# A change to a kernel

A Trainium2 kernel in Tile for eight cores. Each change is traced through the code before it is run; then its result is given, and at the end why.

## The inputs

From the reference program:

~~~python
kernel_name = 'mk_vit_tower_d1_tok_img256_r4_9e0397'
~~~

The reference program's inputs, by name, type and shape, before any split over the cores:

~~~text
x: bfloat16 [64, 128, 64, 3]
L0_tok_ln0_g: bfloat16 [192]
L0_tok_ln0_b: bfloat16 [192]
L0_tok_ln1_g: bfloat16 [128]
L0_tok_ln1_b: bfloat16 [128]
L0_tok_conv1_w: bfloat16 [128, 128, 5, 3]
L0_tok_conv1_b: bfloat16 [128]
L0_tok_conv2_w: bfloat16 [128, 128, 5, 2]
L0_tok_conv2_b: bfloat16 [128]
L0_tok_conv3_w: bfloat16 [256, 128, 5, 2]
L0_tok_conv3_b: bfloat16 [256]
L0_tok_out_w: bfloat16 [128, 64]
L0_tok_out_b: bfloat16 [64]
L0_attn_wqv_w: bfloat16 [1536, 64]
L0_attn_wqv_b: bfloat16 [1536]
L0_attn_wk: bfloat16 [8, 64]
L0_attn_fanin_w: bfloat16 [64, 64]
L0_attn_fanin_b: bfloat16 [64]
L0_ffn_router_w: bfloat16 [32, 64]
L0_ffn_router_b: bfloat16 [32]
L0_ffn_W1: bfloat16 [32, 64, 16]
L0_ffn_b1: bfloat16 [32, 16]
L0_ffn_W2: bfloat16 [32, 16, 64]
L0_ffn_b2: bfloat16 [32, 64]
~~~

## The kernel

This version passes the check below. Parts that the changes do not touch are left out, as marked.

~~~python
from contextlib import ExitStack
from concourse import mybir
import concourse.bass as bass
A = mybir.AluOpType
F = mybir.ActivationFunctionType
ET_ = mybir.EngineType
BF = mybir.dt.bfloat16
F32 = mybir.dt.float32
U32 = mybir.dt.uint32
NB = 8
NH = 8
EPS = 1e-5
TINY = 1e-12
BIG = 1e30
PARTS = [[0, 1, 2, 3, 4, 5, 6], [7]]
DMA_T = (0, 1, 2, 3, 4, 5)
COLD = 27000
FAST = 2
POOL_Z = 2
WARM = 7
URGENT = 0.9
POOL_LAST = 46
WIN = 16
GROUPS = [[0], [1], [2, 3], [4, 5], [6, 7]]
def input_shard_spec():
    return {"x": (("core_a", "core_b", "hbm"), None, None, None)}
class Op:
    __slots__ = ("engs", "cost", "fn", "deps", "prio", "acq", "rel", "lat", "eng", "start", "end", "slot", "seq", "users", "left", "res", "flex")
class Sched:
    def __init__(self):
        self.ops = []
        self.wr = {}
        self.rd = {}
        self.readers = {}
        self.prio = 0
        self.slots = {}
    def pool(self, name, n):
        self.slots[name] = n
    def add(self, eng, cost, fn, r=(), w=(), acq=None, rel=None, lat=200, prio=None, at=None, res=0, flex=False):
        o = Op()
        o.engs = eng if isinstance(eng, dict) else {eng: cost}
        o.cost, o.fn, o.acq, o.rel, o.lat = cost, fn, acq, rel or (), lat
        o.prio = self.prio if prio is None else prio
        o.eng = o.start = o.end = o.slot = None
        o.seq = len(self.ops)
        o.res = res
        o.flex = flex
        deps = set()
        for k in r:
            deps.update(self.wr.get(k, ()))
        for k in w:
            deps.update(self.wr.get(k, ()))
            deps.update(self.rd.get(k, ()))
        for tl in o.rel:
            for d in self.readers.setdefault(tl, []):
                if self.ops[d].engs.keys() != o.engs.keys():
                    deps.add(d)
            self.readers[tl].append(o.seq)
        if at is not None:
            o.start = at
        o.deps = deps
        for k in w:
            self.wr[k] = [o.seq]
            self.rd[k] = []
        for k in r:
            self.rd.setdefault(k, []).append(o.seq)
        self.ops.append(o)
        return o
    def join(self, key, keys):
        self.wr[key] = [d for k in keys for d in self.wr[k]]
        self.rd.setdefault(key, [])
    def run(self):
        ops = self.ops
# ... lines 74 to 82 left out
        def release_op(o):
            t = 0.0
            for d in o.deps:
                p = ops[d]
                same = p.eng in o.engs and len(o.engs) == 1
                t = max(t, p.end + (p.lat if not same else (0 if p.eng == "P" else 120)))
            rt[o.seq] = t
            for e in o.engs:
                ready[e].append(o)
# ... lines 92 to 113 left out
        while n_todo:
# ... lines 115 to 168 left out
            for tl in o.rel:
                tiles_left[tl] -= 1
                tl.last = max(getattr(tl, "last", 0.0), o.end + o.lat)
                if tiles_left[tl] == 0:
                    pk, i = holder[tl]
                    held[pk][i] = False
                    free_at[pk][i] = tl.last
            for u in o.users:
                u.left -= 1
                if u.left == 0:
                    release_op(u)
            n_todo -= 1
            done.append(o)
        done.sort(key=lambda o: (o.start, o.seq))
        return done
def c_act(n, psum=False, ptr=0):
    return ((61 if psum else 112) + 112 * ptr + n) / 1.2
def c_dve(n, psum=False, ptr=0, acc=1):
    return ((62 if psum else 66) + 58 * ptr + n / acc) / 0.96
def c_pe(n, k=1):
    return max(26.0, n / 1.95 + 2.5) * k
def c_tt(n):
    return 140 + 2.11 * n
class Lazy:
    def __init__(self, pool, shape, dt, name):
        self.pool, self.shape, self.dt, self.name, self.t = pool, shape, dt, name, None
        self.slot = None
    def __call__(self):
        if self.t is None:
            nm = self.name if self.slot is None else f"{self.slot[0]}{self.slot[1]}"
            self.t = self.pool.tile(self.shape, self.dt, name=nm)
        return self.t
def kernel(tc, ins, outs):
    nc = tc.nc
    out = outs[0][:]
    ins = {k: v[:] for k, v in ins.items()}
    V, S_, G, PE = nc.vector, nc.scalar, nc.gpsimd, nc.tensor
    with ExitStack() as st:
        cst = st.enter_context(tc.sbuf_pool(name="cst", bufs=1))
        dpool = st.enter_context(tc.sbuf_pool(name="dpool", bufs=1))
        psw = st.enter_context(tc.psum_pool(name="psw", bufs=1))
        sc = Sched()
        sc.pool("w", 4)
# ... lines 212 to 216 left out
        def sb(shape, dt=F32, name="t"):
            uid[0] += 1
            return cst.tile(shape, dt, name=f"{name}_{uid[0]}")
        ring = {}
        def rsb(shape, dt, name, i):
            if (name, i) not in ring:
                ring[name, i] = sb(shape, dt, name)
            return ring[name, i]
        def ps(shape, dt=F32):
            return Lazy(psw, shape, dt, "w")
        def load(key, at):
            o = sc.add({"L": 0}, 0, None, w=[key], at=at)
            return o
        S_.preload_act_table_set("exp_and_others")
        x_sb = sb([128, NB, 192], BF, "x")
        c1w = sb([128, 128, 15], BF, "c1w")
        c2w = sb([128, 128, 10], BF, "c2w")
        c3w = sb([128, 2, 128, 10], BF, "c3w")
        gb = sb([128, 4, 192], BF, "gb")
        cb = sb([128, 1], BF, "cb")
        cb2 = sb([128, 3], BF, "cb2")
        outw = sb([128, 64], BF, "outw")
        ob_bc = sb([128, 64], BF, "ob_bc")
        gcol = sb([128, 2], BF, "gcol")
        wqe = sb([128, 12, 65], BF, "wqe")
        wkc = sb([128, 4], BF, "wkc")
        wkT = sb([128, 8], BF, "wkT")
        misc = sb([128, 128], BF, "misc")
        WV = sb([65, 1024], BF, "WV")
        WQ = sb([65, NH, 2, 64], BF, "WQ")
        FW = sb([65, 96], BF, "FW")
        W1 = sb([128, 512], BF, "W1")
        W2 = sb([128, 4, 64], BF, "W2")
        B2 = sb([128, 64], BF, "B2")
        xr = ins["x"].rearrange("b t j d -> t b (j d)")
        nc.sync.dma_start(out=x_sb[:, 0:1], in_=xr[:, 0:1])
        nc.scalar.dma_start(out=c1w[:], in_=ins["L0_tok_conv1_w"].rearrange("o i h w -> o i (h w)"))
        def bcast(i, nm):
            src = ins["L0_tok_" + nm]
            nc.sync.dma_start(out=gb[:, i, 0:src.shape[0]], in_=src.partition_broadcast(128))
        bcast(0, "ln0_g")
        bcast(1, "ln0_b")
        nc.sync.dma_start(out=cb[:, 0:1], in_=ins["L0_tok_conv1_b"].unsqueeze(1))
        nc.scalar.dma_start(out=c2w[:], in_=ins["L0_tok_conv2_w"].rearrange("o i h w -> o i (h w)"))
        bcast(2, "ln1_g")
        bcast(3, "ln1_b")
        nc.sync.dma_start(out=cb2[:, 0:1], in_=ins["L0_tok_conv2_b"].unsqueeze(1))
        nc.sync.dma_start(out=cb2[:, 1:3], in_=ins["L0_tok_conv3_b"].rearrange("(a p) -> p a", p=128))
        nc.sync.dma_start(out=x_sb[:, 1:NB], in_=xr[:, 1:NB])
        nc.scalar.dma_start(out=c3w[:], in_=ins["L0_tok_conv3_w"].rearrange("(a o) i h w -> o a i (h w)", o=128))
        nc.sync.dma_start(out=wqe[:, :, 0:64], in_=ins["L0_attn_wqv_w"].rearrange("(c p) d -> p c d", p=128))
        nc.sync.dma_start(out=wqe[:, :, 64], in_=ins["L0_attn_wqv_b"].rearrange("(c p) -> p c", p=128))
        wkf = ins["L0_attn_wk"]
        nc.sync.dma_start(out=wkc[:], in_=wkf.flatten().rearrange("(c p) -> p c", p=128))
        nc.sync.dma_start(out=wkT[0:64], in_=wkf.rearrange("h w -> w h"))
        nc.sync.dma_start(out=wkT[64:128], in_=wkf.rearrange("h w -> w h"))
        nc.sync.dma_start(out=outw[:], in_=ins["L0_tok_out_w"])
        nc.sync.dma_start(out=ob_bc[:], in_=ins["L0_tok_out_b"].partition_broadcast(128))
        nc.sync.dma_start(out=gcol[:, 0:1], in_=ins["L0_tok_ln1_g"].unsqueeze(1))
        nc.sync.dma_start(out=gcol[:, 1:2], in_=ins["L0_tok_ln1_b"].unsqueeze(1))
        G.memset(misc[:], 0.0)
        G.memset(W1[:], 0.0)
        G.memset(B2[:], 0.0)
        nc.sync.dma_start(out=misc[0:64, 0:64], in_=ins["L0_attn_fanin_w"])
        nc.sync.dma_start(out=misc[64:96, 0:64], in_=ins["L0_ffn_router_w"])
        nc.sync.dma_start(out=misc[0:64, 64:65], in_=ins["L0_attn_fanin_b"].unsqueeze(1))
        nc.sync.dma_start(out=misc[64:96, 64:65], in_=ins["L0_ffn_router_b"].unsqueeze(1))
        nc.sync.dma_start(out=W1[0:64, :].rearrange("d (e h) -> d e h", h=16), in_=ins["L0_ffn_W1"].rearrange("e d h -> d e h"))
        nc.sync.dma_start(out=W1[64:65, :], in_=ins["L0_ffn_b1"].flatten().unsqueeze(0))
        nc.sync.dma_start(out=W2[:], in_=ins["L0_ffn_W2"].rearrange("e h d -> (e h) d").rearrange("(c p) d -> p c d", p=128))
        nc.sync.dma_start(out=B2[96:128, :], in_=ins["L0_ffn_b2"])
        for key, at in (("x0", 2400), ("gb0", 5650), ("c1w", 4150), ("cb", 6000), ("c2w", 5750), ("gb1", 6600), ("cb2", 7200), ("x", 9300),
                        ("c3w", 10570), ("wqe", 12500), ("wkc", 12800), ("wkT", 13300), ("outw", 14000), ("misc", 16000), ("ffn", 18000)):
            load(key, at)
        ident = sb([128, 128], BF, "ident")
        rot = sb([128, 128], BF, "rot")
        one4 = sb([65, 4], BF, "one4")
        iota = sb([128, 32], F32, "iota")
        mkt = sb([128, 512], BF, "mkt")
        cbf = sb([128, 4], F32, "cbf")
        gcf = sb([128, 2], F32, "gcf")
        xin1 = [sb([128, len(g), 68, 3], BF, "xin1") for g in GROUPS]
        xin2 = [sb([128, len(g), 68, 3], BF, "xin2") for g in GROUPS]
        xin3 = [sb([128, len(g), 68, 2], BF, "xin3") for g in GROUPS]
        XZ = [sb([128, 192], BF, "XZ") for _ in range(NB)]
        XT1 = [sb([65, 128], BF, "XT1") for _ in range(NB)]
        ZT = [sb([128, 128], BF, "ZT") for _ in range(NB)]
        ZZ = [sb([128, 128], BF, "ZZ") for _ in range(2)]
        X5 = [sb([128, 128], BF, "X5") for _ in range(2)]
        XO = [sb([128, 128], BF, "XO") for _ in range(NB)]
        OH = [sb([128, 128], BF, "OH") for _ in range(NB)]
        VF = [sb([128, NH, 65], BF, "VF") for _ in range(NB)]
        OUT = [sb([128, len(p), 64], BF, "OUT") for p in PARTS]
        EVERY = [sb([128, 8, len(p) * 64], BF, "EVERY") for p in PARTS]
        V.memset(one4[:], 0.0)
        V.memset(one4[64:65], 1.0)
        mhalf = sb([128, 1], F32, "mhalf")
        V.memset(mhalf[:], -0.5)
        G.memset(ident[:], 0.0)
        G.affine_select(out=ident[:], in_=ident[:], compare_op=A.not_equal, fill=1.0, base=0,
                        pattern=[[-1, 128]], channel_multiplier=1)
        load("ident", 1500)
        zero = sb([128, 512], BF, "zero")
        V.memset(zero[:], 0.0)
        load("zero", 700)
        wp = ps([128, 512])
        def warm():
            for _ in range(WARM):
                PE.matmul(wp()[:], zero[:, 0:128], zero[:], start=True, stop=True)
        sc.add("P", WARM * 427 / 1.55, warm, r=["zero"], w=[wp], acq=("w", wp), rel=[wp], prio=-2)
        def pads(g):
            for t in (xin1, xin2, xin3):
                G.memset(t[g][:, :, 0:2], 0.0)
                G.memset(t[g][:, :, 66:68], 0.0)
        pads(0)
        P_SETUP, = (0,)
        sc.prio = P_SETUP
        def setup_pool():
            G.tensor_copy(rot[:, 0:64], ident[:, 64:128])
            G.tensor_copy(rot[:, 64:128], ident[:, 0:64])
            for t in XZ[0:1]:
                G.memset(t[:], 0.0)
            for t in XT1[0:1]:
                G.memset(t[64:65], 1.0)
            for t in VF[0:1]:
                G.memset(t[:, :, 64:65], 1.0)
        sc.add("G", 900, setup_pool, r=["ident"], w=["setup0"])
        def setup(key, ops, prio, r=()):
            ks = []
            for i, (c, f) in enumerate(ops):
                sc.add("G", c, f, r=r, w=[(key, i)], prio=prio)
                ks.append((key, i))
            sc.join(key, ks)
        def ms(t, n, v):
            return (60 + 0.5 * n, lambda: G.memset(t, v))
        ops = []
        for g in range(1, len(GROUPS)):
            ops.append((500, lambda g=g: pads(g)))
        ops += [ms(t[:], 192, 0.0) for t in XZ[1:]]
        ops += [ms(t[64:65], 128, 1.0) for t in XT1[1:] + ZT]
        ops += [ms(t[:, :, 64:65], 8, 1.0) for t in VF[1:]]
        ops += [ms(t[:], 128, 0.0) for t in X5]
        ops += [(300, lambda t=t: (G.memset(t[:], 0.0), G.memset(t[:, 64:65], 1.0))) for t in ZZ]
        setup("setup1", ops, 2.5)
        ops = []
        for t in XO:
            ops += [(400, lambda t=t: (G.memset(t[64:96], 0.0), G.memset(t[64:65], 1.0)))]
        ops += [ms(t[:], 128, 0.0) for t in OH]
        ops.append((100, lambda: G.iota(iota[:], pattern=[[1, 32]], base=0, channel_multiplier=0, allow_small_or_imprecise_dtypes=True)))
        def mask():
            G.affine_select(out=mkt[:].rearrange("q (e h) -> q e h", h=16), in_=mkt[:].rearrange("q (e h) -> q e h", h=16),
                            compare_op=A.is_equal, fill=-BIG, base=-96, pattern=[[-1, 32], [0, 16]], channel_multiplier=1)
        sc.add("G", 250, lambda: G.memset(mkt[:], 0.0), w=["mk0"], prio=15)
        sc.add("G", 650, mask, r=["mk0"], w=["mk1"], prio=15)
        sc.add("G", 700, lambda: G.tensor_copy(W1[96:128, :], mkt[96:128, :]), r=["mk1", "ffn"], w=["mk2"], prio=15)
        setup("setup2", ops, 15, r=["mk2"])
        sc.add("A", 100, lambda: S_.copy(cbf[:, 0:1], cb[:]), r=["cb"], w=["cbf"])
        sc.add("A", 100, lambda: S_.copy(cbf[:, 1:4], cb2[:]), r=["cb2"], w=["cbf2"])
        sc.add("A", 100, lambda: S_.copy(gcf[:], gcol[:]), r=["outw"], w=["gcf"])
        def stats(srcs, key_r, n):
            m = len(srcs)
            mv = sb([128, m, 2], F32, "mv")
            s6 = sb([128, m, 6], F32, "s6")
            lg = sb([128, m], F32, "lg")
            r = sb([128, m], F32, "r")
            uid[0] += 1
            k = ("ln", uid[0])
            for i, s in enumerate(srcs):
                sc.add("V", c_dve(n), lambda i=i, s=s: V.bn_stats(s6[:, i], s), r=key_r, w=[(k, "s", i)], res=1 if i == 0 else 0)
            for i in range(m):
                sc.add("V", 75, lambda i=i: V.bn_aggr(mv[:, i], s6[:, i]), r=[(k, "s", i)], w=[(k, "m", i)])
            sc.add("V", 70, lambda: V.tensor_scalar(lg[:], mv[:, :, 1], EPS, None, op0=A.add), r=[(k, "m", i) for i in range(m)], w=[(k, "l")])
            sc.add("G", 345 + 160 * m, lambda: G.tensor_tensor(r[:], lg[:], mhalf[:].to_broadcast([128, m]), op=A.pow), r=[(k, "l")], w=[(k, "r")], res=-1)
            return mv, r, [(k, "m", i) for i in range(m)] + [(k, "r")]
        lnc = [0]
        def ln_apply(fast, dst, srcs, key_r, mv, r, kst, gi, n, key_w, extra=()):
            m = len(srcs)
            lnc[0] = (lnc[0] + 1) % 6
            tmp = rsb([128, 2, 192], F32, "lnt", lnc[0])[:, 0:m, 0:n]
            kt = ("lnt", lnc[0])
            rr = list(key_r) + kst + [f"gb{gi // 2}"] + list(extra)
            rr0 = [k for k in rr if k not in kst[-1:]]
            if fast:
                for b in range(m):
                    sc.add("V", c_dve(n, ptr=1), lambda b=b: V.scalar_tensor_tensor(tmp[:, b], srcs[b], mv[:, b, 0:1], gb[:, gi, 0:n], op0=A.subtract, op1=A.mult), r=rr0, w=[(kt, b)])
                    sc.add("V", c_dve(n, ptr=1), lambda b=b: V.scalar_tensor_tensor(dst[:, b], tmp[:, b], r[:, b:b + 1], gb[:, gi + 1, 0:n], op0=A.mult, op1=A.add), r=rr + [(kt, b)], w=[(key_w, b)])
            else:
                for b in range(m):
                    sc.add("G", 5.0 * n + 50, lambda b=b: G.tensor_scalar(tmp[:, b], srcs[b], mv[:, b, 0:1], r[:, b:b + 1], op0=A.subtract, op1=A.mult), r=rr, w=[(kt, b)])
                sc.add("G", c_tt(m * n), lambda: G.tensor_tensor(tmp, tmp, gb[:, gi, 0:n].unsqueeze(1).to_broadcast([128, m, n]), op=A.mult), r=[f"gb{gi // 2}"], w=[(kt, b) for b in range(m)])
                sc.add("G", c_tt(m * n), lambda: G.tensor_tensor(dst, tmp, gb[:, gi + 1, 0:n].unsqueeze(1).to_broadcast([128, m, n]), op=A.add), r=[(kt, b) for b in range(m)] + list(extra), w=[(key_w, b) for b in range(m)])
            return [(key_w, b) for b in range(m)]
        def conv_wT(name, views, key, prio):
            k = len(views)
            wt = sb([128, k, 128], BF, name)
            keys = []
            for g in range(0, k, 4):
                m = min(4, k - g)
                p = ps([128, 4, 128], BF)
                def tr(g=g, m=m, p=p):
                    for i in range(m):
                        PE.transpose(p()[:, i], views[g + i], ident[:])
                sc.add("P", c_pe(128, m), tr, r=[key, "ident"], w=[p], acq=("w", p), prio=prio)
                e = "VA"[(g // 4) % 2]
                cp = V.tensor_copy if e == "V" else S_.copy
                sc.add(e, c_dve(m * 128, True, acc=2) if e == "V" else c_act(m * 128, True), lambda g=g, m=m, p=p, cp=cp: cp(wt[:, g:g + m], p()[:, 0:m]), r=[p], w=[(name, g)], rel=[p], prio=prio)
                keys.append((name, g))
            return wt, keys
        zxs = {}
        W = {}
        def conv(g):
            bs = GROUPS[g]
            m = len(bs)
            fast = g <= FAST
            ext = ["setup1"] if g else []
            xk = "x0" if g == 0 else "x"
            srcs = [x_sb[:, b] for b in bs]
            mv, r, kst = stats(srcs, [xk], 192)
            kx = ln_apply(fast, xin1[g][:, :, 2:66].rearrange("p b j w -> p b (j w)"), srcs, [xk], mv, r, kst, 0, 192, ("xin1", g), ext)
            if g == 0:
                W["c1"] = conv_wT("c1T", [c1w[:, :, k] for k in range(15)], "c1w", -1)
                W["c2"] = conv_wT("c2T", [c2w[:, :, k] for k in range(10)], "c2w", 1)
                W["c3"] = conv_wT("c3T", [c3w[:, h, :, k] for h in range(2) for k in range(10)], "c3w", 2)
            c1T, k1 = W["c1"]
            p = ps([128, m, 64, 3])
            order = [(dj, 1) for dj in range(5)] + [(dj, dw) for dj in range(5) for dw in (0, 2)]
            step = 15 if g == 0 else 5 if m == 1 else 3
            for c in range(0, 15, step):
                def mm(c=c, p=p):
                    for n in range(c, c + step):
                        dj, dw = order[n]
                        o0, o1 = max(0, 1 - dw), min(3, 4 - dw)
                        PE.matmul(p()[:, :, :, o0:o1], c1T[:, dj * 3 + dw], xin1[g][:, :, dj:dj + 64, o0 + dw - 1:o1 + dw - 1],
                                  start=(n == 0), stop=(n == 14), skip_group_check=True)
                sc.add("P", c_pe(m * (192 if c < 5 and step < 15 else 140), step), mm, r=kx + k1 + ext, w=[p], acq=("w", p) if c == 0 else None)
            h = sb([128, m, 192], F32, "h1")
            kh = ("h1", g)
            sc.add("A", c_act(m * 192, True, 1), lambda p=p, h=h: S_.activation(h[:], p()[:].rearrange("p b j w -> p b (j w)"), F.Relu, bias=cbf[:, 0:1], scale=1.0), r=[p, "cbf"], w=[kh], rel=[p])
# ... lines 455 to 460 left out
                def mm(c=c, p=p):
                    for n in range(c, c + 2):
                        dj, dw = n // 2, n % 2
                        PE.matmul(p()[:], c2T[:, n], xin2[g][:, :, dj:dj + 64, dw:dw + 2], start=(n == 0), stop=(n == 9))
# ... lines 465 to 475 left out
                def mm(hf=hf, p=p):
                    for n in range(10):
                        dj, dw = n // 2, n % 2
                        PE.matmul(p()[:, hf], c3T[:, hf * 10 + n], xin3[g][:, :, dj:dj + 64, dw], start=(n == 0), stop=(n == 9))
# ... lines 480 to 489 left out
                    sc.add("V", c_dve(128, ptr=1, acc=2), lambda b=b, z=z, s=srcs, mv=mv: V.tensor_scalar(z[:, b], s[b], mv[:, b, 0:1], None, op0=A.subtract), r=kh + kst[:1], w=[("z3", g, b)])
# ... lines 491 to 494 left out
            def tr(pt=pt, z=z):
                for b in range(m):
                    PE.transpose(pt()[:, b], z[:, b], ident[:])
# ... lines 498 to 501 left out
            def mm(p=p, zT=zT):
                for b in range(m):
                    PE.matmul(p()[:, b], zT[:, b], W["outwg"][:], start=True, stop=True)
# ... lines 505 to 507 left out
                sc.add("V", c_dve(64, True, ptr=1), lambda p=p, h0=h0, r=r: V.scalar_tensor_tensor(h0[:, 0], p()[:, 0], r[:, 0:1], W["OB"][:], op0=A.mult, op1=A.add), r=[p, "OB"] + kst, w=[("h0", g)], rel=[p])
            else:
                sc.add("V", c_dve(m * 64, True), lambda p=p, h0=h0: V.tensor_tensor(h0[:], p()[:], W["OB"][:].unsqueeze(1).to_broadcast([128, m, 64]), op=A.add), r=[p, "OB"], w=[("h0", g)], rel=[p])
# ... lines 511 to 516 left out
                sc.add("G", 280, lambda i=i, b=b, h0=h0, hx=hx: G.tensor_tensor(hx[:], h0[:, i], XZ[b][:, 64:128], op=A.add), r=[("h0", g), ("xz", b)], w=[("hx", b)], prio=sc.prio + 0.5)
                zxs[b] = hx
        def safe(dst, src, shape, key_r, key_w):
            t1, t2 = sb(shape, F32, "sf"), sb(shape, F32, "sf")
            def f1():
                V.tensor_scalar(t1[:], src, -TINY, None, op0=A.is_gt)
                V.tensor_scalar(t2[:], src, TINY, None, op0=A.is_lt)
            sc.add("V", 150, f1, r=key_r, w=[(key_w, 1)])
            sc.add("V", 75, lambda: V.tensor_tensor(t1[:], t1[:], t2[:], op=A.mult), r=[(key_w, 1)], w=[(key_w, 2)])
            sc.add("V", 80, lambda: V.scalar_tensor_tensor(dst, t1[:], 3 * TINY, src, op0=A.mult, op1=A.add), r=[(key_w, 2)], w=[key_w])
        def attn_consts():
# ... lines 528 to 532 left out
            sc.add("V", c_dve(260), lambda: V.tensor_tensor(wqs[:], wqe[:, 0:4], rw[:].unsqueeze(2).to_broadcast([128, 4, 65]), op=A.mult), r=["rw", "wqe"], w=["wqs"])
            pq, pv = ps([65, 4, 128], BF), ps([65, 4, 128], BF)
            for p, src, kr in ((pq, wqs, "wqs"), (pv, wqe[:, 4:8], "wqe")):
                def tr(p=p, src=src):
                    for c in range(4):
                        PE.transpose(p()[:, c], src[:, c], ident[:])
                sc.add("P", c_pe(128, 4), tr, r=[kr], w=[p], acq=("w", p))
            for d in range(2):
                sc.add("A" if d == 0 else "V", c_act(512, True) if d == 0 else c_dve(512, True, acc=2), lambda d=d: (S_.copy if d == 0 else V.tensor_copy)(WQ[:, :, d, :], pq()[:].rearrange("p c (a w) -> p (c a) w", a=2)), r=[pq], w=[("WQ", d)], rel=[pq])
# ... lines 542 to 546 left out
            WKM = sb([128, 2, NH, 2, 2 * WIN - 1], BF, "WKM")
            C3 = sb([128, NH, 128], BF, "C3")
            nq = sb([128, 8], F32, "nq")
            def f():
                V.memset(WKM[:], 0.0)
                V.memset(C3[64:128], 0.0)
            sc.add("V", 1580, f, w=["wkm0"])
            def f():
                for th in range(2):
                    sl = slice(th * 64, th * 64 + 64)
                    V.tensor_copy(WKM[sl, 0, :, th, WIN - 1], awk[sl])
                    V.tensor_scalar(WKM[sl, 1, :, th, WIN - 1], awk[sl], 0.5, None, op0=A.mult)
                V.tensor_scalar(nq[:], awk[:], -0.5, None, op0=A.mult)
# ... lines 560 to 562 left out
        def proj_consts():
            outwg = sb([128, 64], BF, "outwg")
            b1c = sb([128, 128], BF, "b1c")
            OB = sb([128, 64], F32, "OB")
            W["outwg"], W["OB"] = outwg, OB
            sc.add("V", 140, lambda: V.tensor_scalar(outwg[:], outw[:], gcf[:, 0:1], None, op0=A.mult), r=["outw", "gcf"], w=["outwg"])
            sc.add("V", 140, lambda: V.tensor_copy(b1c[:], gcol[:, 1:2].to_broadcast([128, 128])), r=["outw"], w=["b1c"])
            p = ps([128, 64])
            sc.add("P", c_pe(64), lambda: PE.matmul(p()[:], b1c[:], outw[:], start=True, stop=True), r=["b1c"], w=[p], acq=("w", p))
            sc.add("V", 135, lambda: V.tensor_tensor(OB[:], p()[:], ob_bc[:], op=A.add), r=[p], w=["OB"], rel=[p])
        def late_consts():
            p = ps([128, 8, 128], BF)
            def tr():
                for c in range(4):
                    PE.transpose(p()[0:65, c], wqe[:, 8 + c], ident[:])
                PE.transpose(p()[:, 4], misc[:], ident[:])
            sc.add("P", c_pe(128, 5), tr, r=["wqe", "misc"], w=[p], acq=("w", p))
            sc.add("A", c_act(512, True), lambda: S_.copy(WV[:, 512:1024].rearrange("p (c w) -> p c w", w=128), p()[0:65, 0:4]), r=[p], w=["WVb"], rel=[p])
            def f():
                V.tensor_copy(FW[:], p()[0:65, 4, 0:96])
            sc.add("V", 140, f, r=[p], w=["FW0"], rel=[p])
            sc.add("V", 100, lambda: V.tensor_scalar(FW[0:64, 0:64], FW[0:64, 0:64], 0.5, None, op0=A.mult), r=["FW0"], w=["FW"])
        qs, xTs = {}, {}
        def pre(b):
            su = "setup0" if b == 0 else "setup1"
            p = ps([128, 128])
            def f(p=p):
                PE.matmul(p()[:], XZ[b][:, 64:192], ident[:], start=True, stop=False)
                PE.matmul(p()[:], XZ[b][:, 0:128], rot[:], start=False, stop=True)
# ... lines 592 to 595 left out
                sc.add("V", 130, lambda: V.tensor_copy(XT1[b][0:64], xT[0:64].rearrange("p a t -> p (a t)")), r=[("xT", b), su], w=[("XT1", b)])
            else:
                sc.add("G", 350, lambda: G.tensor_copy(XT1[b][0:64], xT[0:64].rearrange("p a t -> p (a t)")), r=[("xT", b), su], w=[("XT1", b)])
            q = sb([128, NH, 128], BF, "q")
            for g in range(2):
                p = ps([128, 4, 128])
                def f(g=g, p=p):
                    for h in range(4):
                        PE.matmul(p()[:, h], WQ[:, g * 4 + h].rearrange("p a w -> p (a w)"), XT1[b][:], start=True, stop=True)
                sc.add("P", c_pe(128, 4), f, r=[("XT1", b), ("WQ", 0), ("WQ", 1)], w=[p], acq=("w", p))
                sc.add("A", c_act(512, True), lambda g=g, p=p: S_.copy(q[:, g * 4:g * 4 + 4], p()[:]), r=[p], w=[("q", b, g)], rel=[p])
            p2 = ps([128, 512])
            sc.add("P", c_pe(512), lambda: PE.matmul(p2()[:], XT1[b][:], WV[:, 0:512], start=True, stop=True), r=[("XT1", b), "WVf"], w=[p2], acq=("w", p2), prio=sc.prio + 1)
            sc.add("A", c_act(512, True), lambda: S_.copy(VF[b][:, :, 0:64], p2()[:].rearrange("p (h w) -> p h w", w=64)), r=[p2, su], w=[("VF", b)], rel=[p2], prio=sc.prio + 1)
            p3 = ps([128, 512])
            vb = sb([128, 512], BF, "vb")
            sc.add("P", c_pe(512), lambda: PE.matmul(p3()[:], XT1[b][:], WV[:, 512:1024], start=True, stop=True), r=[("XT1", b), "WVb"], w=[p3], acq=("w", p3), prio=sc.prio + 1)
            sc.add("A", c_act(512, True), lambda: S_.copy(vb[:], p3()[:]), r=[p3], w=[("vb", b)], rel=[p3], prio=sc.prio + 1)
            qs[b], xTs[b] = (q, vb), xT
        Ss = {}
        def l1(b):
            q, xT = qs[b][0], xTs[b]
            S = Lazy(psw, [128, NH, 2, 64], F32, "S")
# ... lines 619 to 622 left out
            def nmax():
                return sum(D.slot[0] != "DA" for D in units)
            for g in range(2):
                def init(g=g):
                    n = nmax()
                    for h in range(4 * g, 4 * g + 4):
                        PE.matmul(S()[:, h, :, 0:n], q[:, h], W["C3"][:, h, 0:2 * n].rearrange("p (a t) -> p a t", a=2), start=(h % 4 == 0), stop=False, skip_group_check=True)
                        PE.matmul(S()[:, h, :, 0:n], W["C3"][:, h], xT[:, :, 0:n], start=False, stop=False, skip_group_check=True)
                sc.add("P", c_pe(96, 8), init, r=kq + ["WKM"], w=[S], acq=("S", S) if g == 0 else None)
            for n in range(64):
                D = Lazy(dpool, [128, NH, 128], BF, "D")
                units.append(D)
                def ew(D=D):
                    act = D.slot[0] == "DA"
                    k = "a" if act else "m"
                    c = D.col = cnt[k] + (nmax() if act else 0)
                    cnt[k] += 1
                    xv = xT[:, 0, c:c + 1]
                    if act:
                        S_.activation(D()[:], q[:], F.Abs, bias=xv, scale=-1.0)
                    elif D.slot[0] == "DG":
                        G.tensor_scalar(D()[:], q[:], xv, None, op0=A.max)
                    else:
                        V.tensor_scalar(D()[:], q[:], xv, None, op0=A.max)
                engs = {"V": 396, "A": 1040}
                if b < NB - 1 or n <= POOL_LAST:
                    engs["G"] = 2814
                sc.add(engs, 396, ew, r=kq, w=[D], acq=({"V": "DV", "G": "DG", "A": "DA"}, D), lat=190)
                def mm(D=D):
                    j = D.col % WIN
                    c0 = D.col - j
                    act = D.slot[0] == "DA"
                    for h in range(NH):
                        PE.matmul(S()[:, h, :, c0:c0 + WIN], D()[:, h], W["WKM"][:, 1 if act else 0, h, :, WIN - 1 - j:2 * WIN - 1 - j], start=False, stop=True, skip_group_check=True)
                sc.add("P", 208, mm, r=[D, "WKM", (S, "init")], w=[(S, n)], rel=[D], lat=190)
                sc.ops[-1].deps.update(sc.wr[S])
        pt_ = {b: (i, p.index(b)) for i, p in enumerate(PARTS) for b in p}
        def exchange(i):
            with tc.collective(replica_groups=[list(range(8))], shared_outs=[EVERY[i][:]], sems=1) as cc:
                (recv,) = cc.sems
                inc = cc.remote_dma_broadcast_einops(EVERY[i][:], OUT[i][:].rearrange("p b w -> p (b w)"), remote_sem=recv, repeat="R p f -> S p R f")
                cc.wait_inc(recv, inc, acquire=[EVERY[i][:]])
            ov = out.rearrange("(r b) t w -> t r b w", b=NB)
            for j, b in enumerate(PARTS[i]):
                eng = nc.scalar if b == NB - 1 else nc.sync
                eng.dma_start(out=ov[:, :, b], in_=EVERY[i][:, :, j * 64:j * 64 + 64])
        def post(b):
            last = b == NB - 1
            vb = qs[b][1]
            S = Ss[b]
            Sv = lambda: S()[:].rearrange("p h a t -> p h (a t)")
            E = rsb([128, NH, 128], BF, "E", b % 2)
            if last:
                for g in range(2):
                    sc.add("A", c_act(512, True), lambda g=g: S_.activation(E[:, 4 * g:4 * g + 4], Sv()[:, 4 * g:4 * g + 4], F.Exp, scale=-0.25), r=[(S, n) for n in range(64)], w=[("E", b % 2, g)], rel=[S])
            else:
                sc.add("A", c_act(1024, True), lambda: S_.activation(E[:], Sv(), F.Exp, scale=-0.25), r=[(S, n) for n in range(64)], w=[("E", b % 2, 0), ("E", b % 2, 1)], rel=[S])
            rden = sb([128, NH], F32, "rden")
            P = rsb([128, NH, 64], BF, "P", b % 2)
            bfs = rsb([128, NH, 65], F32, "bfs", b % 2)
            pb = [ps([128, 4, 65]), ps([128, 4, 65])]
            for g in range(2):
                def f(g=g):
                    for h in range(4):
                        PE.matmul(pb[g]()[:, h], E[:, 4 * g + h], VF[b][:, 4 * g + h], start=(h == 0), stop=False, skip_group_check=True)
                    PE.matmul(pb[g]()[:, :, 64], XT1[b][:], one4[:], start=False, stop=True, skip_group_check=True)
                sc.add("P", c_pe(65, 4) + 140, f, r=[("E", b % 2, g), ("VF", b)], w=[pb[g]], acq=("w", pb[g]))
                if not last:
                    sc.add("A", c_act(260, True), lambda g=g: S_.copy(bfs[:, 4 * g:4 * g + 4], pb[g]()[:]), r=[pb[g]], w=[("bfs", b % 2, g)], rel=[pb[g]])
            if not last:
                sc.add("V", 100, lambda: V.reciprocal(rden[:], bfs[:, :, 64]), r=[("bfs", b % 2, 0), ("bfs", b % 2, 1)], w=[("rden", b, 0), ("rden", b, 1)])
            VB = rsb([128, NH, 64], BF, "VB", b % 2)
            rb = lambda g, n: rden[:, g:g + n].unsqueeze(2).to_broadcast([128, n, 64])
            vb3 = vb[:].rearrange("p (h w) -> p h w", w=64)
            if last:
                for g in range(2):
                    hs = slice(4 * g, 4 * g + 4)
                    sc.add("V", 100, lambda g=g, hs=hs: V.reciprocal(rden[:, hs], pb[g]()[:, :, 64]), r=[pb[g]], w=[("rden", b, g)], rel=[pb[g]])
                    sc.add("V", c_dve(256, True), lambda g=g, hs=hs: V.tensor_tensor(P[:, hs], pb[g]()[:, :, 0:64], rb(4 * g, 4), op=A.mult), r=[pb[g], ("rden", b, g)], w=[("P", b % 2, g)], rel=[pb[g]])
                    e, eng = ("G", G) if g == 0 else ("V", V)
                    sc.add(e, c_tt(256) if g == 0 else c_dve(256), lambda g=g, hs=hs, eng=eng: eng.tensor_tensor(VB[:, hs], vb3[:, hs], rb(4 * g, 4), op=A.mult), r=[("vb", b), ("rden", b, g)], w=[("VB", b % 2, g)])
            else:
                for g in range(2):
                    sc.add("G", c_tt(256), lambda g=g: G.tensor_tensor(P[:, 4 * g:4 * g + 4], bfs[:, 4 * g:4 * g + 4, 0:64], rb(4 * g, 4), op=A.mult), r=[("bfs", b % 2, g), ("rden", b, g)], w=[("P", b % 2, g)])
                sc.add("G", c_tt(512), lambda: G.tensor_tensor(VB[:], vb3, rb(0, 8), op=A.mult), r=[("vb", b), ("rden", b, 0), ("rden", b, 1)], w=[("VB", b % 2, 0), ("VB", b % 2, 1)])
            ET = rsb([128, NH, 128], BF, "ET", b % 2)
            if b in DMA_T:
                sc.add("Q", 2000, lambda: nc.sync.dma_start_transpose(out=ET[:], in_=E[:].rearrange("p h t -> p (h t)")), r=[("E", b % 2, 0), ("E", b % 2, 1)], w=[("ET", b % 2, 0), ("ET", b % 2, 1)], lat=2600)
            else:
                for g in range(2):
                    pt = ps([128, 4, 128], BF)
                    def f(g=g, pt=pt):
                        for h in range(4):
                            PE.transpose(pt()[:, h], E[:, 4 * g + h], ident[:])
                    sc.add("P", c_pe(128, 4), f, r=[("E", b % 2, g)], w=[pt], acq=("w", pt))
                    sc.add("A", c_act(512, True), lambda g=g, pt=pt: S_.copy(ET[:, 4 * g:4 * g + 4], pt()[:]), r=[pt], w=[("ET", b % 2, g)], rel=[pt])
            j = b % 2
            if last:
                po = ps([64, 128])
                eg = sb([64, 128], F32, "egT")
                for g in range(2):
                    def f(g=g):
                        for h in range(4 * g, 4 * g + 4):
                            PE.matmul(po()[:], P[:, h], ident[:], start=(h == 0), stop=False)
                    sc.add("P", c_pe(128, 4), f, r=[("P", j, g)] + ([po] if g else []), w=[po], acq=None if g else ("w", po))
                for g in range(2):
                    def f(g=g):
                        for h in range(4 * g, 4 * g + 4):
                            PE.matmul(po()[:], VB[:, h], ET[:, h], start=False, stop=(h == NH - 1))
                    sc.add("P", c_pe(128, 4), f, r=[("ET", j, g), ("VB", j, g), po], w=[po])
                sc.add("A", c_act(128, True), lambda: S_.activation(eg[:], po()[:], F.Tanh, scale=0.851), r=[po], w=[("eg", b)], rel=[po])
                sc.add("V", c_dve(128, True), lambda: V.scalar_tensor_tensor(ZT[b][0:64], eg[:], 1.0, po()[:], op0=A.add, op1=A.mult), r=[po, ("eg", b), "setup1"], w=[("ZT", b)], rel=[po])
            else:
                po = ps([128, 64])
                def f():
                    for h in range(NH):
                        PE.matmul(po()[:], ident[:], P[:, h], start=(h == 0), stop=False)
                sc.add("P", c_pe(64, 8), f, r=[("P", b % 2, 0), ("P", b % 2, 1)], w=[po], acq=("w", po))
                def f():
                    for h in range(NH):
                        PE.matmul(po()[:], ET[:, h], VB[:, h], start=False, stop=(h == NH - 1))
                sc.add("P", c_pe(64, 8), f, r=[("ET", b % 2, 0), ("ET", b % 2, 1), ("VB", b % 2, 0), ("VB", b % 2, 1)], w=[po])
                eg = sb([128, 64], F32, "eg")
                sc.add("A", c_act(64, True), lambda: S_.activation(eg[:], po()[:], F.Tanh, scale=0.851), r=[po], w=[("eg", b)], rel=[po])
                sc.add("V", 135, lambda: V.scalar_tensor_tensor(ZZ[j][:, 0:64], eg[:], 1.0, po()[:], op0=A.add, op1=A.mult), r=[po, ("eg", b), "setup1"], w=[("zz", j)], rel=[po])
                if b in DMA_T:
                    sc.add("Q", 1300, lambda: nc.sync.dma_start_transpose(out=ZT[b][:], in_=ZZ[j][:]), r=[("zz", j)], w=[("ZT", b)], lat=2200)
                else:
                    pz = ps([128, 128], BF)
                    sc.add("P", c_pe(128), lambda: PE.transpose(pz()[:], ZZ[j][:], ident[:]), r=[("zz", j)], w=[pz], acq=("w", pz))
                    sc.add("A", c_act(128, True), lambda: S_.copy(ZT[b][0:64], pz()[0:64]), r=[pz, "setup1"], w=[("ZT", b)], rel=[pz])
            py = ps([128, 64])
            sc.add("P", c_pe(64), lambda: PE.matmul(py()[:], ZT[b][0:65], FW[:, 0:64], start=True, stop=True), r=[("ZT", b), "FW"], w=[py], acq=("w", py))
            h1 = sb([128, 64], F32, "hh")
            sc.add("V", 135, lambda: V.tensor_tensor(h1[:], py()[:], zxs[b][:], op=A.add), r=[py, ("hx", b)], w=[("hh", b)], rel=[py])
            mv, r, kst = stats([h1[:]], [("hh", b)], 64)
            pn, pe_ = ("V", V) if last else ("G", G)
            sc.add(pn, 225 if last else 370, lambda: pe_.tensor_scalar(X5[j][:, 0:64], h1[:], mv[:, 0, 0:1], r[:, 0:1], op0=A.subtract, op1=A.mult), r=[("hh", b), "setup1"] + kst, w=[("x5", j)])
            px = ps([128, 128], BF)
            sc.add("P", c_pe(128), lambda: PE.transpose(px()[:], X5[j][:], ident[:]), r=[("x5", j)], w=[px], acq=("w", px))
            sc.add("A", c_act(128, True), lambda: S_.copy(XO[b][0:64], px()[0:64]), r=[px, "setup2"], w=[("XO", b)], rel=[px])
            pl = ps([128, 32])
            sc.add("P", c_pe(32), lambda: PE.matmul(pl()[:], XO[b][0:65], FW[:, 64:96], start=True, stop=True), r=[("XO", b), "FW"], w=[pl], acq=("w", pl))
            m8 = sb([128, 8], F32, "m8")
            i8 = sb([128, 8], U32, "i8")
            fi = sb([128, 1], F32, "fi")
            sc.add("V", 102, lambda: V.max(m8[:], pl()[:]), r=[pl], w=[("m8", b)], rel=[pl])
            sc.add("V", 102, lambda: V.max_index(i8[:], m8[:], pl()[:]), r=[("m8", b), pl], w=[("i8", b)], rel=[pl])
            sc.add(pn, 69 if last else 100, lambda: pe_.tensor_copy(fi[:], i8[:, 0:1]), r=[("i8", b)], w=[("fi", b)])
            sc.add(pn, 146 if last else 210, lambda: pe_.tensor_scalar(OH[b][:, 96:128], iota[:], fi[:], None, op0=A.is_equal), r=[("fi", b), "setup2"], w=[("OH", b)])
            p4 = ps([128, 128], BF)
            sc.add("P", c_pe(128), lambda: PE.transpose(p4()[:], OH[b][:], ident[:]), r=[("OH", b)], w=[p4], acq=("w", p4))
            sc.add("A", c_act(128, True), lambda: S_.copy(XO[b][96:128], p4()[96:128]), r=[p4], w=[("XOh", b)], rel=[p4])
            HT = rsb([128, 4, 128], BF, "HT", b % 2)
            n = 2 if last else 4
            for k, c0 in enumerate(range(0, 4, n)):
                ph = ps([128, n, 128])
                def f(c0=c0, ph=ph):
                    for c in range(n):
                        PE.matmul(ph()[:, c], W1[:, (c0 + c) * 128:(c0 + c + 1) * 128], XO[b][:], start=True, stop=True)
                sc.add("P", c_pe(128, n), f, r=[("XO", b), ("XOh", b), "setup2"], w=[ph], acq=("w", ph))
                kw = [("HT", b % 2, k)] if last else [("HT", b % 2, 0), ("HT", b % 2, 1)]
                if k == 0:
                    sc.add("A", c_act(n * 128, True), lambda c0=c0, ph=ph: S_.activation(HT[:, c0:c0 + n], ph()[:], F.Relu), r=[ph], w=kw, rel=[ph])
                else:
                    sc.add("V", c_dve(n * 128, True), lambda c0=c0, ph=ph: V.tensor_scalar(HT[:, c0:c0 + n], ph()[:], 0.0, None, op0=A.max), r=[ph], w=kw, rel=[ph])
            pf = ps([128, 64])
            sc.add("P", c_pe(64), lambda: PE.matmul(pf()[:], XO[b][:], B2[:], start=True, stop=False), r=[("XO", b), ("XOh", b), "ffn"], w=[pf], acq=("w", pf))
            def f():
                for c in range(4):
                    PE.matmul(pf()[:], HT[:, c], W2[:, c], start=False, stop=(c == 3))
            sc.add("P", c_pe(64, 4), f, r=[("HT", b % 2, 0), ("HT", b % 2, 1)], w=[pf])
            sc.add("V", 135, lambda: V.scalar_tensor_tensor(OUT[pt_[b][0]][:, pt_[b][1]], pf()[:], 0.0, h1[:], op0=A.max, op1=A.add), r=[pf, ("hh", b)], w=[("OUT", b)], rel=[pf])
        pr = [0]
        def stage(f, *a):
            pr[0] += 10
            sc.prio = pr[0]
            f(*a)
        sc.prio = 0
        proj_consts()
        conv(0)
        sc.prio = 3
        attn_consts()
        late_consts()
        sc.prio = 0.5
        pre(0)
        stage(conv, 1)
# ... lines 810 to 825 left out
        for b in GROUPS[4]:
            stage(pre, b)
        for b in range(4, NB):
            stage(l1, b)
            if b == NB - 1:
                pr[0] -= 25
            stage(post, b)
# ... lines 833 to 841 left out
~~~

## The check

Each version is built for the chip and then run in the instruction-level simulator with its race detector on. The run must end, and the outputs must be finite and agree with the reference within bounds. A version can fail by a data race, a semaphore race, a deadlock, NaN or inf, wrong values, a read of memory that it has not written, or a refusal by the build. The simulator fills memory that was never written with NaN and refuses most reads of bytes that still belong to an earlier tile. Tile gives a tile its slot at its first write; tiles of one tag take their slots in the order in which the code first writes them, while other ready work may be reordered; a deadlock over slots is found when the kernel is built.

## Change 1, to the kernel above

~~~diff
--- before.py
+++ after.py
@@ -248,6 +248,7 @@
         W1 = sb([128, 512], BF, "W1")
         W2 = sb([128, 4, 64], BF, "W2")
         B2 = sb([128, 64], BF, "B2")
+        rb_bc = sb([128, 32], BF, "rb_bc")
         xr = ins["x"].rearrange("b t j d -> t b (j d)")
         nc.sync.dma_start(out=x_sb[:, 0:1], in_=xr[:, 0:1])
         nc.scalar.dma_start(out=c1w[:], in_=ins["L0_tok_conv1_w"].rearrange("o i h w -> o i (h w)"))
@@ -283,6 +284,7 @@
         nc.sync.dma_start(out=misc[64:96, 64:65], in_=ins["L0_ffn_router_b"].unsqueeze(1))
         nc.sync.dma_start(out=W1[0:64, :].rearrange("d (e h) -> d e h", h=16), in_=ins["L0_ffn_W1"].rearrange("e d h -> d e h"))
         nc.sync.dma_start(out=W1[64:65, :], in_=ins["L0_ffn_b1"].flatten().unsqueeze(0))
+        nc.sync.dma_start(out=rb_bc[:], in_=ins["L0_ffn_router_b"].partition_broadcast(128))
         nc.sync.dma_start(out=W2[:], in_=ins["L0_ffn_W2"].rearrange("e h d -> (e h) d").rearrange("(c p) d -> p c d", p=128))
         nc.sync.dma_start(out=B2[96:128, :], in_=ins["L0_ffn_b2"])
         for key, at in (("x0", 2400), ("gb0", 5650), ("c1w", 4150), ("cb", 6000), ("c2w", 5750), ("gb1", 6600), ("cb2", 7200), ("x", 9300),
@@ -291,7 +293,7 @@
         ident = sb([128, 128], BF, "ident")
         rot = sb([128, 128], BF, "rot")
         one4 = sb([65, 4], BF, "one4")
-        iota = sb([128, 32], F32, "iota")
+        iota = sb([128, 32], U32, "iota")
         mkt = sb([128, 512], BF, "mkt")
         cbf = sb([128, 4], F32, "cbf")
         gcf = sb([128, 2], F32, "gcf")
@@ -361,7 +363,8 @@
         ops = []
         for t in XO:
             ops += [(400, lambda t=t: (G.memset(t[64:96], 0.0), G.memset(t[64:65], 1.0)))]
-        ops += [ms(t[:], 128, 0.0) for t in OH]
+        ops += [ms(t[:], 128, 0.0) for t in OH[:-1]]
+        ops.append((300, lambda: (G.memset(OH[NB - 1][:], 0.0), G.memset(OH[NB - 1][:, 64:65], 1.0))))
         ops.append((100, lambda: G.iota(iota[:], pattern=[[1, 32]], base=0, channel_multiplier=0, allow_small_or_imprecise_dtypes=True)))
         def mask():
             G.affine_select(out=mkt[:].rearrange("q (e h) -> q e h", h=16), in_=mkt[:].rearrange("q (e h) -> q e h", h=16),
@@ -680,13 +683,19 @@
             rden = sb([128, NH], F32, "rden")
             P = rsb([128, NH, 64], BF, "P", b % 2)
             bfs = rsb([128, NH, 65], F32, "bfs", b % 2)
-            pb = [ps([128, 4, 65]), ps([128, 4, 65])]
+            if last:
+                pS = Lazy(psw, [128, NH, 2, 64], F32, "S")
+                pb = [lambda g=g: pS()[:, 4 * g:4 * g + 4].rearrange("p h a t -> p (h a t)")[:, 0:260].rearrange("p (h w) -> p h w", w=65) for g in range(2)]
+                tb, slots = [pS, pS], [("S", pS), None]
+            else:
+                pb = [ps([128, 4, 65]), ps([128, 4, 65])]
+                tb, slots = pb, [("w", p) for p in pb]
             for g in range(2):
                 def f(g=g):
                     for h in range(4):
                         PE.matmul(pb[g]()[:, h], E[:, 4 * g + h], VF[b][:, 4 * g + h], start=(h == 0), stop=False, skip_group_check=True)
                     PE.matmul(pb[g]()[:, :, 64], XT1[b][:], one4[:], start=False, stop=True, skip_group_check=True)
-                sc.add("P", c_pe(65, 4) + 140, f, r=[("E", b % 2, g), ("VF", b)], w=[pb[g]], acq=("w", pb[g]))
+                sc.add("P", c_pe(65, 4) + 140, f, r=[("E", b % 2, g), ("VF", b)], w=[pb[g]], acq=slots[g])
                 if not last:
                     sc.add("A", c_act(260, True), lambda g=g: S_.copy(bfs[:, 4 * g:4 * g + 4], pb[g]()[:]), r=[pb[g]], w=[("bfs", b % 2, g)], rel=[pb[g]])
             if not last:
@@ -697,8 +706,8 @@
             if last:
                 for g in range(2):
                     hs = slice(4 * g, 4 * g + 4)
-                    sc.add("V", 100, lambda g=g, hs=hs: V.reciprocal(rden[:, hs], pb[g]()[:, :, 64]), r=[pb[g]], w=[("rden", b, g)], rel=[pb[g]])
-                    sc.add("V", c_dve(256, True), lambda g=g, hs=hs: V.tensor_tensor(P[:, hs], pb[g]()[:, :, 0:64], rb(4 * g, 4), op=A.mult), r=[pb[g], ("rden", b, g)], w=[("P", b % 2, g)], rel=[pb[g]])
+                    sc.add("V", 100, lambda g=g, hs=hs: V.reciprocal(rden[:, hs], pb[g]()[:, :, 64]), r=[pb[g]], w=[("rden", b, g)], rel=[tb[g]])
+                    sc.add("V", c_dve(256, True), lambda g=g, hs=hs: V.tensor_tensor(P[:, hs], pb[g]()[:, :, 0:64], rb(4 * g, 4), op=A.mult), r=[pb[g], ("rden", b, g)], w=[("P", b % 2, g)], rel=[tb[g]])
                     e, eng = ("G", G) if g == 0 else ("V", V)
                     sc.add(e, c_tt(256) if g == 0 else c_dve(256), lambda g=g, hs=hs, eng=eng: eng.tensor_tensor(VB[:, hs], vb3[:, hs], rb(4 * g, 4), op=A.mult), r=[("vb", b), ("rden", b, g)], w=[("VB", b % 2, g)])
             else:
@@ -757,22 +766,38 @@
             sc.add("V", 135, lambda: V.tensor_tensor(h1[:], py()[:], zxs[b][:], op=A.add), r=[py, ("hx", b)], w=[("hh", b)], rel=[py])
             mv, r, kst = stats([h1[:]], [("hh", b)], 64)
             pn, pe_ = ("V", V) if last else ("G", G)
-            sc.add(pn, 225 if last else 370, lambda: pe_.tensor_scalar(X5[j][:, 0:64], h1[:], mv[:, 0, 0:1], r[:, 0:1], op0=A.subtract, op1=A.mult), r=[("hh", b), "setup1"] + kst, w=[("x5", j)])
-            px = ps([128, 128], BF)
-            sc.add("P", c_pe(128), lambda: PE.transpose(px()[:], X5[j][:], ident[:]), r=[("x5", j)], w=[px], acq=("w", px))
-            sc.add("A", c_act(128, True), lambda: S_.copy(XO[b][0:64], px()[0:64]), r=[px, "setup2"], w=[("XO", b)], rel=[px])
             pl = ps([128, 32])
-            sc.add("P", c_pe(32), lambda: PE.matmul(pl()[:], XO[b][0:65], FW[:, 64:96], start=True, stop=True), r=[("XO", b), "FW"], w=[pl], acq=("w", pl))
+            if last:
+                xc = sb([128, 64], BF, "xc")
+                XC = sb([64, 128], BF, "XC")
+                lt = sb([128, 32], F32, "lt")
+                sc.add("V", c_dve(64, ptr=1, acc=2), lambda: V.tensor_scalar(xc[:], h1[:], mv[:, 0, 0:1], None, op0=A.subtract), r=[("hh", b)] + kst[:1], w=[("xc", b)], prio=sc.prio - 0.5)
+                px = ps([64, 128], BF)
+                sc.add("P", c_pe(128), lambda: PE.transpose(px()[:], xc[:], ident[:]), r=[("xc", b)], w=[px], acq=("w", px))
+                sc.add("A", c_act(128, True), lambda: S_.copy(XC[:], px()[:]), r=[px], w=[("XC", b)], rel=[px])
+                sc.add("P", c_pe(32), lambda: PE.matmul(pl()[:], XC[:], FW[0:64, 64:96], start=True, stop=True), r=[("XC", b), "FW"], w=[pl], acq=("w", pl))
+                sc.add("V", c_dve(64, ptr=2, acc=2), lambda: V.tensor_scalar(OH[b][:, 0:64], h1[:], mv[:, 0, 0:1], r[:, 0:1], op0=A.subtract, op1=A.mult), r=[("hh", b), "setup2"] + kst, w=[("x5", j)])
+                sc.add("V", 155, lambda: V.scalar_tensor_tensor(lt[:], pl()[:], r[:, 0:1], rb_bc[:], op0=A.mult, op1=A.add), r=[pl, "ffn"] + kst, w=[("lt", b)], rel=[pl])
+                logits, kl, rl = lt, ("lt", b), []
+            else:
+                sc.add("G", 545, lambda: G.tensor_scalar(X5[j][:, 0:64], h1[:], mv[:, 0, 0:1], r[:, 0:1], op0=A.subtract, op1=A.mult), r=[("hh", b), "setup1"] + kst, w=[("x5", j)])
+                px = ps([128, 128], BF)
+                sc.add("P", c_pe(128), lambda: PE.transpose(px()[:], X5[j][:], ident[:]), r=[("x5", j)], w=[px], acq=("w", px))
+                sc.add("A", c_act(128, True), lambda: S_.copy(XO[b][0:64], px()[0:64]), r=[px, "setup2"], w=[("XO", b)], rel=[px])
+                sc.add("P", c_pe(32), lambda: PE.matmul(pl()[:], XO[b][0:65], FW[:, 64:96], start=True, stop=True), r=[("XO", b), "FW"], w=[pl], acq=("w", pl))
+                logits, kl, rl = pl, pl, [pl]
+            lv = lambda: (logits() if logits is pl else logits)[:]
             m8 = sb([128, 8], F32, "m8")
             i8 = sb([128, 8], U32, "i8")
-            fi = sb([128, 1], F32, "fi")
-            sc.add("V", 102, lambda: V.max(m8[:], pl()[:]), r=[pl], w=[("m8", b)], rel=[pl])
-            sc.add("V", 102, lambda: V.max_index(i8[:], m8[:], pl()[:]), r=[("m8", b), pl], w=[("i8", b)], rel=[pl])
-            sc.add(pn, 69 if last else 100, lambda: pe_.tensor_copy(fi[:], i8[:, 0:1]), r=[("i8", b)], w=[("fi", b)])
-            sc.add(pn, 146 if last else 210, lambda: pe_.tensor_scalar(OH[b][:, 96:128], iota[:], fi[:], None, op0=A.is_equal), r=[("fi", b), "setup2"], w=[("OH", b)])
+            sc.add("V", 102, lambda: V.max(m8[:], lv()), r=[kl], w=[("m8", b)], rel=rl)
+            sc.add("V", 102, lambda: V.max_index(i8[:], m8[:], lv()), r=[("m8", b), kl], w=[("i8", b)], rel=rl)
+            sc.add(pn, 105 if last else 210, lambda: pe_.tensor_tensor(OH[b][:, 96:128], iota[:], i8[:, 0:1].to_broadcast([128, 32]), op=A.is_equal), r=[("i8", b), "setup2"], w=[("OH", b)])
             p4 = ps([128, 128], BF)
-            sc.add("P", c_pe(128), lambda: PE.transpose(p4()[:], OH[b][:], ident[:]), r=[("OH", b)], w=[p4], acq=("w", p4))
-            sc.add("A", c_act(128, True), lambda: S_.copy(XO[b][96:128], p4()[96:128]), r=[p4], w=[("XOh", b)], rel=[p4])
+            sc.add("P", c_pe(128), lambda: PE.transpose(p4()[:], OH[b][:], ident[:]), r=[("OH", b)] + ([("x5", j)] if last else []), w=[p4], acq=("w", p4))
+            if last:
+                sc.add("A", c_act(128, True), lambda: S_.copy(XO[b][:], p4()[:]), r=[p4, "setup2"], w=[("XO", b), ("XOh", b)], rel=[p4])
+            else:
+                sc.add("A", c_act(128, True), lambda: S_.copy(XO[b][96:128], p4()[96:128]), r=[p4], w=[("XOh", b)], rel=[p4])
             HT = rsb([128, 4, 128], BF, "HT", b % 2)
             n = 2 if last else 4
             for k, c0 in enumerate(range(0, 4, n)):
~~~

### Trace

1. The hunks, in order.
 - New SBUF tile `rb_bc` [128,32] BF, and a sync-queue DMA that fills it from `L0_ffn_router_b` with `partition_broadcast(128)`.
 - `iota` changes from F32 to U32.
 - `OH[7]` gets zeros plus ones in column 64; the other `OH` tiles keep plain zeros.
 - In `post(7)`, the `pb` pair becomes two views of one "S"-shaped PSUM tile `pS`, with `acq` ("S", pS) for g=0 and None for g=1. `rel` becomes `tb[g]`, which is `pS`.
 - In `post(7)`, the router works on `xc` (mean removed, unscaled), with `XC`, `lt`, and a scale by `r` plus bias afterwards. The normalised row goes to `OH[7][:, 0:64]`, and one transpose fills `XO[7]`.
 - For every b, `fi` goes away and the one-hot becomes a `tensor_tensor` of `iota` against `i8[:, 0:1]`.

2. `rb_bc`. The DMA writes all 128 partitions × 32 bf16 (64 bytes). The source has 32 entries, since `misc[64:96, 64:65]` takes the same tensor as 32 rows. Does it cast, which the Trainium skill gives to GpSimd queues only? The same input already goes by `nc.sync` into the BF tile `misc`, so source and destination dtypes agree. The one reader is the `lt` instruction. The "ffn" key is only a time in the planner; the real wait comes from the tile's access history. The DMA is traced during setup, before any planned op is emitted, so writer precedes reader.

3. `iota` as U32. `G.iota(iota[:], pattern=[[1, 32]], base=0, channel_multiplier=0, ...)` writes 0..31 into 32 four-byte elements. Do other readers still expect floats? The only printed reader was the removed `tensor_scalar` against `fi`; the new one is `tensor_tensor(OH[b][:, 96:128], iota[:], i8[:, 0:1].to_broadcast([128, 32]), op=A.is_equal)`. Both inputs are U32, since `i8` is declared U32 and `max_index` writes it. If the engine converts to fp32, values up to 31 are exact. The output is 1 or 0 in bf16, at column 96+index as before. All operands are SBUF tiles starting at partition 0, so GpSimd (b<7) meets no PSUM operand and VectorE (b=7) meets no differing quadrants. The Trainium skill does not list a dtype limit on a comparison here.

4. `OH[7]`. The setup op runs `G.memset(OH[NB - 1][:], 0.0)` and then column 64 to 1.0, same engine, overlapping bytes, tracked. Could the memset be emitted after the data lands? The column 0:64 write has r "setup2", and the one-hot write has r "setup2"; `sc.join` makes that key hold every setup op. Both writes therefore follow in emission.

5. `XO[7]`. The transpose of `OH[7]` gives rows 0..63 = normalised x, row 64 = ones, rows 65..95 = zeros, rows 96..127 = one-hot. That matches the old layout, where `XO` rows 64:96 held zeros with ones at row 64. Does the transpose wait for both halves? Its r is `[("OH", b)] + [("x5", j)]`, so both are emitted before it. `S_.copy(XO[b][:], p4()[:])` writes all 128 rows and carries both keys `("XO", b)` and `("XOh", b)`, which the W1 and B2 matmuls read.

6. The S slot. `pS` is [128,8,2,64] F32: 1024 words, 4096 bytes, two banks. View g takes heads 4g..4g+3, 4×128 = 512 words, so g=0 starts at bank offset 0 and g=1 at the second bank. Each uses 260 of 512 words as 4×65. The `start=(h == 0)` of g=1 clears bits only in its own bank, so it cannot disturb g=0. Within a bank, h=0 clears, h=1..3 find clear bits and overwrite, and the `one4` matmul adds to column 64 of each head: the earlier arithmetic. VectorE reads 65 words of each head, all written.

7. Could g=1 be planned before g=0, with `pS` still lacking a slot? The g=1 op has no key tying it to g=0; it reads `("E", 1, 1)` and `("VF", 7)`. If g=0 were held back for want of a slot, g=1 could be planned before `pS` holds one. The two Exp halves have equal priority and equal dependencies, and both run on A one after another, with g=0 the earlier `seq`. So E half 0 is finished about 0.48 µs before half 1. The slot: S(7) holds one; the other was S(6)'s, freed by the Exp of `post(6)`. With l1(6) at X, `post(6)` is at X+10 and l1(7) at X+20, while `post(7)` is at X+5 after `pr[0] -= 25`. The Exp of 6 waits on S(6)'s 64 units, which outrank those of l1(7), and itself outranks l1(7)'s Abs units on A; the Exp of 7 waits for all 64 units of l1(7). The slot is thus free long before. The selection rule and the S slot count lie in left-out lines of `run` and the setup, so this closes on priorities and the printed `("S", S)` use, with a small remainder.

8. Release of `pS`. Four `rel` entries (reciprocal and multiply for each g) are all on V; each g's pair follows that g's matmuls by the `pb[g]` key. No later op acquires "S", so nothing can wait on this tile. Shape and tag equal the other S tiles, so PSUM does not grow. While V reads bank 0 the PE may write bank 1; different banks do not collide, as the Trainium skill's PSUM page says.

9. The lambdas as keys: `w=[pb[g]]` and `r=[pb[g]]` use the same function object, which hashes by identity. In the last branch nothing passes `pb[g]` to `rel` or `acq`; `tb` and `slots` carry the Lazy. The `bfs` copy that uses `rel=[pb[g]]` sits under `if not last`, where `pb` holds Lazy tiles.

10. Router algebra. Before: logits = ((h1−mean)·r)·Wr + bias, with the bias in FW row 64. Now `xc` = h1−mean in bf16, transposed to `XC` [64,128] and multiplied by `FW[0:64, 64:96]`, 64 rows contracted. Does the 0.5 factor touch these columns? It is applied to `FW[0:64, 0:64]` only. Then `lt` = pl·r + rb. Rounding moves from the scaled to the unscaled value, with similar relative size; a near-tied expert can differ, as with any bf16 rounding.

11. Operand legality. `px` [64,128] BF takes the transpose of a bf16 [128,64] input. `lt` reads one PSUM input, one F32 pointer and one SBUF tensor, so the two-PSUM-input rule is met. `pl` has a single `rel`, on the `lt` op; `lv()` reads `lt` for the last b and `pl()` otherwise, with `rl` matching. `kst[:1]` is the mean key and full `kst` includes `r` where `r` is used.

12. Weighing. Tile supplies the semaphores for every moved access, so no race follows from the planner's keys. The riskiest new access is the first write through `pb[1]`, which relies on g=0 having taken the slot; E half 0 finishing first and S(6)'s early release close it. Lesser doubts are the U32 comparison at build and a flipped expert from the moved rounding. No certain fault is found; a pass is expected.

Verdict before the run: it passes the check (chance of passing: 83 in 100).

### Result

The version was refused by the build.

~~~text
AssertionError: tensor_tensor on nc.gpsimd: is_equal with in0 dt.uint32, in1 dt.uint32 and out dt.bfloat16 has no Pool-engine datapath: with a floating-point out the Pool engine runs only pow, or add, subtract and mult on floating-point inputs (neuron-cc: NCC_IBIR766 "the Pool engine only supports pow/add/subtract/mult for float TensorTensor", or NCC_IXCG966 / NCC_IXCG083 when in0 is a 32- or 64-bit integer); use nc.vector.tensor_tensor
~~~

## Trying a fix

The message names a `tensor_tensor` on `nc.gpsimd`: `is_equal`, in0 and in1 uint32, out bfloat16. With a floating-point output that engine runs only `pow`, or `add`, `subtract` and `mult` on floating-point inputs. In `post(b)`, `pn, pe_` is `("G", G)` unless `last`. So for b = 0 to 6 the change's new one-hot line compares the U32 `iota` with the U32 `i8[:, 0:1]` on GpSimd and writes the BF tile `OH[b]`. The old line was a `tensor_scalar` against the F32 `fi`. Step 3 checked placement and exactness, not the operation. A float `iota` would not help, since `is_equal` is outside the list. Kept as a `tensor_tensor`, the comparison needs an engine that has it in that form: VectorE, as the message advises and as b = 7 already uses. That keeps the removal of `fi`. The other printed GpSimd `tensor_tensor` calls use add, mult or pow.

~~~diff
--- before.py
+++ after.py
@@ -792,5 +792,5 @@
             sc.add("V", 102, lambda: V.max(m8[:], lv()), r=[kl], w=[("m8", b)], rel=rl)
             sc.add("V", 102, lambda: V.max_index(i8[:], m8[:], lv()), r=[("m8", b), kl], w=[("i8", b)], rel=rl)
-            sc.add(pn, 105 if last else 210, lambda: pe_.tensor_tensor(OH[b][:, 96:128], iota[:], i8[:, 0:1].to_broadcast([128, 32]), op=A.is_equal), r=[("i8", b), "setup2"], w=[("OH", b)])
+            sc.add("V", 105, lambda: V.tensor_tensor(OH[b][:, 96:128], iota[:], i8[:, 0:1].to_broadcast([128, 32]), op=A.is_equal), r=[("i8", b), "setup2"], w=[("OH", b)])
             p4 = ps([128, 128], BF)
             sc.add("P", c_pe(128), lambda: PE.transpose(p4()[:], OH[b][:], ident[:]), r=[("OH", b)] + ([("x5", j)] if last else []), w=[p4], acq=("w", p4))
~~~

All eight one-hot comparisons now go to VectorE, so the refused GpSimd form is gone. The keys `("i8", b)`, `"setup2"` and `("OH", b)` stay, and no tile is added. The planner's order may shift, since seven small operations move to V. What the refusal may have hidden is the rest of change 1: the first write through `pS` in `post(7)`, and an expert flipped by the router's moved rounding. Neither looks faulty, so a pass is likely. Chance of passing: 82 in 100.

The patched version passed the check.

The run confirms that the build accepts the one-hot on VectorE for all eight batches, and the check passes; the patched version was not run on a chip. This cures the fault. It gives up GpSimd's share of that work and leaves `pn, pe_` unused. The pass does not prove the `pS` and router hunks one by one.

## Why change 1 failed

The deciding rule comes from the message: on the Pool engine a `tensor_tensor` is judged by its operation and its dtypes together, and with a floating-point output no comparison is among the forms that run. Before the change these lines were protected because equality was a `tensor_scalar` against the F32 `fi`, a different instruction, which the build accepted on GpSimd.

On a chip. The build refuses this version, so no program exists and nothing reaches a chip.

The trace in hindsight. Step 3 went wrong. It saw that the new `tensor_tensor` runs on GpSimd for b<7, checked memory, quadrants and exactness, and took having found no dtype limit on a comparison as permission. In effect it assumed that an operation legal as `tensor_scalar` stays legal as `tensor_tensor` on that engine.

The printed code offered a warning: every printed `G.tensor_tensor` of the original kernel uses mult, add or pow on float tiles, while equality was done by `pe_.tensor_scalar` after `pe_.tensor_copy(fi[:], i8[:, 0:1])` made the index a float. No printed line of the original kernel shows GpSimd comparing two tensors.

Step 12 called the U32 comparison a lesser doubt and put the `pS` slot first; the order was the reverse. Step 7 also leaned on inferred priorities; the patched version keeps those `pS` lines and passed.

To carry over. When a change adds or alters a tensor_tensor on GpSimd, also in place of a tensor_scalar, check the operation together with all three dtypes against what the Pool engine runs: by this message, a floating-point output allows only pow, or add, subtract and mult on floating-point inputs.
